# A change to a kernel

A Trainium2 kernel in raw Bass. Each change is traced through the code before it is run; then its result is given, and at the end why.

## The inputs

The reference program's inputs, by name, type and shape:

~~~text
L0_attn_a_hidden_states: float32 [16, 1024, 256]
L0_attn_a_Wq: float32 [256, 256]
L0_attn_a_Wk: float32 [256, 256]
L0_attn_a_Wv: float32 [256, 256]
L0_attn_a_Wb: float32 [256, 4]
L0_attn_a_conv_q_w: float32 [256, 4]
L0_attn_a_conv_k_w: float32 [256, 4]
L0_attn_a_conv_v_w: float32 [256, 4]
L0_attn_a_local_w: float32 [256, 7]
L0_attn_a_mid_w: float32 [256, 25]
L0_attn_a_r_w1: float32 [312, 624]
L0_attn_a_r_b1: float32 [624]
L0_attn_a_r_w2: float32 [624, 16]
L0_attn_a_r_b2: float32 [16]
L0_attn_a_mix_w: float32 [4, 64]
L0_attn_a_onorm_w: float32 [64]
L0_attn_a_Wo: float32 [256, 256]
L0_attn_b_w_qkv: float32 [768, 256]
L0_attn_b_w_out: float32 [256, 256]
L0_ffn_slot_init: float32 [64, 256]
L0_ffn_slot_scale: float32 [64, 1]
L0_ffn_w1: float32 [128, 512]
L0_ffn_b1: float32 [128]
L0_ffn_w2: float32 [64, 128]
L0_ffn_b2: float32 [64]
L0_ffn_gru_wih: float32 [768, 256]
L0_ffn_gru_whh: float32 [768, 256]
L0_ffn_gru_bih: float32 [768]
L0_ffn_gru_bhh: float32 [768]
L0_ffn_wv: float32 [256, 256]
L0_ffn_bv: float32 [256]
L0_ffn_wo: float32 [256, 256]
L0_ffn_bo: float32 [256]
L0_ffn_tau: float32 [1]
~~~

## The kernel

This version passes the check below. Parts that the changes do not touch are left out, as marked.

~~~python
from collections import namedtuple
from contextlib import ExitStack
import numpy as np
import concourse.bass as bass
from concourse import mybir
ALU = mybir.AluOpType
ACT = mybir.ActivationFunctionType
AX = mybir.AxisListType
F32 = mybir.dt.float32
BF16 = mybir.dt.bfloat16
P = 128
SEQS, L, D = 16, 1024, 256
T = L // P
HALVES = D // P
BANK = 512
NB = L // BANK
H, DH = 4, 64
MID, LOCAL = 25, 7
SHIFTS, CG = 4, 32
GROUPS = D // CG
MID_STEPS, LOCAL_STEPS = -(-MID // SHIFTS), -(-LOCAL // SHIFTS)
PAD = SHIFTS * (MID_STEPS - 1)
PATHS = 4
FEATS = 14 * H
# ... lines 25 to 28 left out
EPS = 1e-5
SLOTS, FH, TOPK = 64, 128, 8
# ... lines 31 to 34 left out
CHUNK = 32
BLOCKS = P // CHUNK
def chain_of(eng, sem):
    count = [0]
    def settle(ins):
        count[0] += 1
        ins.then_inc(sem, 1)
        eng.wait_ge(sem, count[0])
    return settle
def bc(ap, n):
    return ap.unsqueeze(len(ap.shape)).to_broadcast(list(ap.shape) + [n])
def named(kind, **things):
# ... lines 47 to 57 stand in the diff
        def sb(name, shape, dt=F32):
            return tmp.enter_context(nc.sbuf_tensor(name, shape, dt))
        taps = sb("su_taps", [P, (MID_STEPS + LOCAL_STEPS) * GROUPS])
# ... lines 61 to 79 left out
        with nc.Block() as block:
# ... lines 81 to 121 left out
            def _(pool):
                nc.gpsimd.memset(mean64[:], 1.0 / SLOTS).then_inc(s.const, 1)
                nc.gpsimd.memset(k.mhalf[:], -0.5).then_inc(s.const, 1)
                nc.gpsimd.memset(k.xn[:, :, D:D + 1], 1.0).then_inc(s.const, 1)
# ... lines 126 to 159 left out
            def _(pe):
# ... lines 161 to 170 left out
                pe.wait_ge(s.back, 1)
# ... lines 172 to 175 left out
                pe.wait_ge(s.back, 2)
# ... lines 177 to 185 left out
                        nc.tensor.matmul(ps[:, 5 + c, 0:D], wv[:, a, c * P:(c + 1) * P], woT[:, a, :],
                                         start=(a == 0), stop=(a == HALVES - 1))
                for a in range(HALVES):
# ... lines 189 to 238 stand in the diff
        return ap.rearrange("p t d -> p (t d)").rearrange("p (a l) -> p a l", a=HALVES)
    vT, acc = channel_major(m.delta_tm), channel_major(m.ev[:])
    sq = [channel_major(m.local_tm), channel_major(m.mid_tm)]
    outs = [m.kT, vT, m.qT]
    AB = 6
    GRAM = (4, 0, 2, 4)
    BETA, SS = slice(0, T * H), (slice(2 * T * H, 3 * T * H), slice(4 * T * H, 5 * T * H))
    with nc.Block() as block:
        @block.gpsimd
        def _(pool):
            nc.gpsimd.memset(pre[:, :, :, 0:3], 0.0).then_inc(s.padded, 1)
            pool.wait_ge(s.padded, 1)
            nc.gpsimd.memset(rep[:, :, 0:PAD + SHIFTS - 1], 0.0).then_inc(s.padded, 1)
        @block.sync
        def _(sp):
            sp.wait_ge(s.padded, 2)
            sp.wait_ge(s.silu, 2 * HALVES)
            for sh in range(SHIFTS):
                for g in range(P // CG):
                    sp.dma_start(rep[CG * sh:CG * (sh + 1), g::P // CG, PAD + sh:PAD + L],
                                 vT[CG * g:CG * (g + 1), :, 0:L - sh]).then_inc(s.rep, 16)
            sp.wait_ge(s.a, T)
            for b in range(BLOCKS):
                part = slice(CHUNK * b, CHUNK * (b + 1))
                sp.dma_start(bounce[0, b].rearrange("g r c -> r g c"),
                             by_blocks(A, P)[part, :, part]).then_inc(s.blocks_out, 16)
            sp.wait_ge(s.rep, 16 * SHIFTS * (P // CG))
            sp.wait_ge(s.blocks_out, 16 * BLOCKS)
        @block.tensor
        def _(pe):
            def to_token_major(i):
                pe.wait_ge(s.silu, HALVES * (i + 1))
                if i == 0:
                    pe.wait_ge(s.a, 6)
                for u in range(T // 2):
                    if i == 1:
                        pe.wait_ge(s.tm, u + 1)
# ... lines 276 to 279 left out
                    last.then_inc(s.turned, 1)
            def sums_of_squares(i):
                for a in range(HALVES):
                    pe.wait_ge(s.squared, HALVES * i + a + 1)
                    for t in range(T):
                        first = SS[i].start + t * H + 2 * a
# ... lines 286 to 295 stand in the diff
                            last = nc.tensor.matmul(ps[:, u % 4, :], w[:, c, a * P:(a + 1) * P],
                                                    k.xnT[:, c, n * BANK:(n + 1) * BANK],
                                                    start=(c == 0), stop=(c == HALVES - 1))
                        last.then_inc(s.proj, 1)
# ... lines 300 to 304 left out
            last.then_inc(s.beta, 1)
            pe.wait_ge(s.tanh, 1)
            sums_of_squares(0)
            pe.wait_ge(s.pre, 3 * HALVES * NB)
            for u in range(T // 2):
                if u == 3:
                    pe.wait_ge(s.a, 2)
                for j in range(2):
                    t = 2 * u + j
                    for h in range(H):
                        part = slice(DH * (h % 2), DH * (h % 2) + DH)
# ... lines 316 to 325 left out
        def _(act):
            def evacuate(i):
                for a in range(HALVES):
                    for n in range(NB):
                        u = (i * HALVES + a) * NB + n
                        act.wait_ge(s.proj, u + 1)
                        if i == 2:
                            act.wait_ge(s.conv, a + 1)
                        nc.scalar.activation(pre[:, i % 2, a, 3 + n * BANK:3 + (n + 1) * BANK], ps[:, u % 4, :],
                                             ACT.Copy).then_inc(s.pre, 1)
            def silu(i):
                for a in range(HALVES):
                    act.wait_ge(s.conv, HALVES * i + a + 1)
                    nc.scalar.activation(outs[i][:, a, :], acc[:, a, :], ACT.Silu).then_inc(s.silu, 1)
            def square(i):
                act.wait_ge(s.silu, HALVES * (2 * i + 1))
                for a in range(HALVES):
                    nc.scalar.activation(sq[i][:, a, :], outs[2 * i][:, a, :], ACT.Square).then_inc(s.squared, 1)
            def to_token_major(i, dst):
                for u in range(T // 2):
# ... lines 346 to 351 stand in the diff
            square(0)
            evacuate(2)
            act.wait_ge(s.beta, 1)
            nc.scalar.activation(m.beta[:], ps[:, AB, BETA], ACT.Tanh, scale=0.5).then_inc(s.tanh, 1)
            silu(1)
# ... lines 357 to 361 left out
        def _(dve):
            settle = chain_of(dve, s.dve)
            def convolve(i, halves=range(HALVES)):
                tap = (1, 2, 0)[i]
                for a in halves:
                    dve.wait_ge(s.pre, (i * HALVES + a + 1) * NB)
                    if i:
                        dve.wait_ge(s.silu, HALVES * (i - 1) + a + 1)
                    src = pre[:, i % 2, a, :]
                    settle(nc.vector.tensor_scalar(acc[:, a, :], src[:, 0:L], k.cw[:, tap, a, 0:1], None, ALU.mult))
                    for j in range(1, 4):
                        ins = nc.vector.scalar_tensor_tensor(acc[:, a, :], src[:, j:j + L], k.cw[:, tap, a, j:j + 1],
                                                             acc[:, a, :], ALU.mult, ALU.add)
                        if j < 3:
# ... lines 376 to 381 stand in the diff
            dve.wait_ge(s.tanh, 1)
            settle(nc.vector.tensor_scalar(m.beta[:], m.beta[:], 0.5, 0.5, ALU.mult, ALU.add))
            dve.wait_ge(s.sums, 1)
            nc.vector.tensor_scalar(m.ss[:, 0, :], ps[:, AB, SS[0]], 1e-12, None, ALU.add).then_inc(s.ss, 1)
            dve.wait_ge(s.ss, 1)
# ... lines 387 to 389 left out
            for half in range(HALVES):
                convolve(2, (half,))
                for u in (2 * half, 2 * half + 1):
                    dve.wait_ge(s.gram, u + 1)
                    for odd in range(2):
                        nc.vector.tensor_tensor(
                            by_blocks(A, P)[:, 2 * u * H + odd:(2 * u + 2) * H:2],
                            ps[:, GRAM[u] + odd, :].rearrange("p (g n) -> p g n", n=P),
                            bc(m.negd[:, 2 * u * H + odd:(2 * u + 2) * H:2], P), ALU.mult).then_inc(s.a, 1)
            dve.wait_ge(s.sums, 2)
            nc.vector.tensor_scalar(m.ss[:, 1, :], ps[:, AB, SS[1]], 1e-12, None, ALU.add)
    clear(nc, s)
def long_convolutions(nc, k, m, rep, TT, bounce, ps, s):
# ... lines 403 to 416 left out
        def _(pool):
            nc.gpsimd.memset(X, 0.0).then_inc(s.zeroed, 1)
            pool.wait_ge(s.zeroed, 1)
            nc.gpsimd.memset(X.rearrange("p i j -> p (i j)")[:, 0:CHUNK * CHUNK:CHUNK + 1], 1.0).then_inc(s.zeroed, 1)
            pool.wait_ge(s.zeroed, 2)
            nc.gpsimd.memset(TT, 0.0).then_inc(s.zeroed, 1)
            pool.wait_ge(s.zeroed, 3)
            nc.gpsimd.memset(Xd[:], 0.0).then_inc(s.zeroed, 1)
            nc.gpsimd.tensor_tensor(m.rn[:], m.ss[:], k.mhalf[:].rearrange("p (i n) -> p i n", i=2),
                                    ALU.pow).then_inc(s.rnorm, 1)
        @block.sync
        def _(sp):
            sp.dma_start(block_a, bounce[0].rearrange("b g r c -> (b g) r c")).then_inc(s.blocks, 16)
            sp.wait_ge(s.inverse, 1)
            sp.dma_start(bounce[1].rearrange("b g r c -> (b g) r c"), X).then_inc(s.inverse_out, 16)
            sp.wait_ge(s.inverse, 2)
            sp.dma_start(bounce[2].rearrange("b g r c -> (b g) r c"), XT).then_inc(s.inverse_out, 16)
            sp.wait_ge(s.inverse_out, 32)
            sp.wait_ge(s.zeroed, 4)
            for b in range(BLOCKS):
                if b < 3:
                    left = CHUNK * (b % 2)
                    sp.dma_start(by_blocks(Xd, 2 * CHUNK)[rows(b), :, left:left + CHUNK],
                                 bounce[1, b].rearrange("g r c -> r g c")).then_inc(s.inverse_in, 16)
                sp.dma_start(by_blocks(TT, P)[rows(b), :, rows(b)],
                             bounce[2, b].rearrange("g r c -> r g c")).then_inc(s.inverse_in, 16)
            sp.wait_ge(s.inverse_in, 16 * (2 * BLOCKS - 1))
# ... lines 444 to 470 left out
        def _(act):
            for c, dst in enumerate((m.mid_tm, m.local_tm)):
                for u in range(4 * c, 4 * c + 4):
                    a, n = units[u][1:]
                    act.wait_ge(s.conv, u + 1)
                    nc.scalar.activation(out_cm(a, n * BANK, BANK), ps[:, u % 4, :].rearrange("p (r d) -> p r d", d=D),
                                         ACT.Copy).then_inc(s.evac, 1)
                if c:
                    act.wait_ge(s.inverse_out, 32)
                for v in range(T // 2):
                    act.wait_ge(s.turned, c * (T // 2) + v + 1)
                    nc.scalar.activation(dst[:, 2 * v:2 * v + 2, :].rearrange("p t d -> p (t d)"),
                                         ps[:, 4 + v, :], ACT.Copy).then_inc(s.tm, 1)
# ... lines 484 to 504 left out
def delta_rule(nc, k, m, A, TT, ps, s):
    Xd = m.delta_tm[:].rearrange("p t (h n) -> p (t h) n", n=2 * CHUNK)
    C, HALF = CHUNK, 2 * CHUNK
# ... lines 508 to 510 left out
    with ExitStack() as tmp:
        def sb(name, shape):
            return tmp.enter_context(nc.sbuf_tensor(name, shape, F32))
# ... lines 514 to 517 left out
        S = sb("dr_s", [P, HALVES, P])
# ... lines 519 to 523 left out
        def bank(b, n, first=0):
            return ps[:, b, first:first + H * n].rearrange("p (h n) -> p h n", h=H)
        y5, x10, t01 = bank(L5, C), bank(L5, C, H * C), bank(L5, HALF, 2 * H * C)
        squares = sb("dr_squares", [P, 2, 6, D])
        with_delta = A[:, 0:4, :].rearrange("p (b t) (n d) -> p b (t n) d", b=2, d=D)
        paths = [m.local_tm, m.mid_tm, m.v_tm]
# ... lines 530 to 532 left out
        at, y6, t6 = bank(AT_T, P), bank(L6, HALF), bank(AT_T, HALF)
# ... lines 534 to 745 left out
def route(nc, k, m, ps, s):
    with ExitStack() as tmp:
        def sb(name, shape):
            return tmp.enter_context(nc.sbuf_tensor(name, shape, F32))
        F = m.feats
        var = sb("ro_var", [P, T, 4 * H])
# ... lines 752 to 759 left out
            def _(act):
                for n in range(NB):
                    act.wait_ge(s.ft_ps, n + 1)
                    nc.scalar.activation(FT[:, n * BANK:(n + 1) * BANK], ps[0:FEATS, n, :], ACT.Copy).then_inc(s.ft, 1)
                for n in range(NB):
                    for c in range(HC):
                        u = n * HC + c
                        rows = P if c < HC - 1 else HLAST
                        act.wait_ge(s.h1_ps, u + 1)
                        nc.scalar.activation(h1T[0:rows, c, n * BANK:(n + 1) * BANK], ps[0:rows, 2 + u % 4, :], ACT.Silu,
                                             bias=k.rb1[0:rows, c:c + 1]).then_inc(s.h1, 1)
                act.wait_ge(s.shifted, 1)
                nc.scalar.activation(lg[:].rearrange("p n c -> p (n c)"), lg[:].rearrange("p n c -> p (n c)"),
                                     ACT.Exp).then_inc(s.exp, 1)
# ... lines 774 to 834 left out
def mix_and_project(nc, k, m, ps, s):
    with ExitStack() as tmp:
        def sb(name, shape):
            return tmp.enter_context(nc.sbuf_tensor(name, shape, F32))
        part = [sb(f"mi_part{i}", [P, T, D]) for i in range(PATHS)]
# ... lines 840 to 842 left out
        paths = [m.local_tm, m.mid_tm, m.delta_tm, m.v_tm]
# ... lines 844 to 849 left out
        mixed, weighted = part[0], part[1]
        with nc.Block() as block:
            @block.gpsimd
            def _(pool):
                nc.gpsimd.tensor_tensor(by_head(part[2]), by_head(paths[2]), weight(2), ALU.mult).then_inc(s.part, 1)
                pool.wait_ge(s.mixed, 1)
                nc.gpsimd.tensor_tensor(weighted[:], mixed[:], k.mixw[:].unsqueeze(1).to_broadcast([P, T, D]),
# ... lines 857 to 862 stand in the diff
                nc.vector.tensor_tensor(by_head(part[0]), by_head(paths[0]), weight(0), ALU.mult)
                settle(nc.vector.tensor_tensor(by_head(part[1]), by_head(paths[1]), weight(1), ALU.mult))
                nc.vector.tensor_tensor(part[0][:], part[0][:], part[1][:], ALU.add)
                settle(nc.vector.tensor_tensor(by_head(part[3]), by_head(paths[3]), weight(3), ALU.mult))
                settle(nc.vector.tensor_tensor(part[0][:], part[0][:], part[3][:], ALU.add))
                dve.wait_ge(s.part, 1)
                nc.vector.tensor_tensor(mixed[:], part[0][:], part[2][:], ALU.add).then_inc(s.mixed, 1)
                dve.wait_ge(s.square, 1)
                settle(nc.vector.tensor_reduce(ms[:, 0, :], by_head(sq), AX.X, ALU.add))
                settle(nc.vector.tensor_scalar(ms[:, 0, :], ms[:, 0, :], 1.0 / DH, EPS, ALU.mult, ALU.add))
                nc.vector.reciprocal(ms[:, 2, :], ms[:, 0, :]).then_inc(s.sq_free, 1)
                dve.wait_ge(s.square, 2)
                settle(nc.vector.tensor_reduce(ms[:, 1, :], by_head(sq), AX.X, ALU.add))
                dve.wait_ge(s.sq_free, 1)
                settle(nc.vector.tensor_tensor(ms[:, 1, :], ms[:, 1, :], ms[:, 2, :], ALU.mult))
                settle(nc.vector.tensor_scalar(ms[:, 1, :], ms[:, 1, :], 1.0 / DH, EPS, ALU.mult, ALU.add))
                nc.vector.tensor_tensor(ms[:, 2, :], ms[:, 1, :], ms[:, 0, :], ALU.mult).then_inc(s.scale_in, 1)
                dve.wait_ge(s.scale, 1)
                for u in range(T // 2):
                    rows = slice(2 * u * H, (2 * u + 2) * H)
                    nc.vector.tensor_tensor(by_head(part[2])[:, rows], by_head(weighted)[:, rows], bc(ms[:, 3, rows], DH),
                                            ALU.mult).then_inc(s.normed, 1)
# ... lines 885 to 894 stand in the diff
                nc.scalar.activation(flat(sq), flat(mixed), ACT.Square).then_inc(s.square, 1)
                act.wait_ge(s.weighted, 1)
                act.wait_ge(s.sq_free, 1)
                nc.scalar.activation(flat(sq), flat(weighted), ACT.Square).then_inc(s.square, 1)
                for n in range(NB):
                    act.wait_ge(s.turned, HALVES * n + 1)
                    nc.scalar.activation(oT[:, 0, n * BANK:(n + 1) * BANK], ps[:, HALVES * n, :], ACT.Copy).then_inc(s.ot0, 1)
            @block.tensor
            def _(pe):
                for n in range(NB):
                    for a in range(HALVES):
                        for i in range(BANK // P):
                            t = n * (BANK // P) + i
                            pe.wait_ge(s.normed, t // 2 + 1)
                            last = nc.tensor.transpose(ps[:, HALVES * n + a, i * P:(i + 1) * P],
                                                       part[2][:, t, a * P:(a + 1) * P], k.ident[:])
                        last.then_inc(s.turned, 1)
                for t in range(T):
                    n = t // (BANK // P)
                    pe.wait_ge(s.ot0, n + 1)
                    pe.wait_ge(s.ot1, n + 1)
                    for a in range(HALVES):
                        last = nc.tensor.matmul(ps[:, 4 + t // 2, (t % 2) * D:(t % 2 + 1) * D], oT[:, a, t * P:(t + 1) * P],
                                                k.wo[:, a, :], start=(t % 2 == 0 and a == 0), stop=(a == HALVES - 1),
                                                skip_group_check=True)
# ... lines 920 to 926 stand in the diff
        hT = sb(f"{tag}_ht", [FH, L])
        lg = sb(f"{tag}_lg", [P, T, SLOTS])
# ... lines 929 to 939 left out
        memT = sb(f"{tag}_memt", [P, HALVES, SLOTS])
        values = sb(f"{tag}_values", [SLOTS, D])
# ... lines 942 to 948 stand in the diff
                    last.then_inc(s.h_ps, 1)
                for t in range(T):
# ... lines 951 to 953 left out
                last.then_inc(s.logits, 1)
# ... lines 955 to 959 left out
                for n in range(NB):
# ... lines 961 to 963 left out
                    last.then_inc(s.at_ps, 1)
# ... lines 965 to 987 left out
                last.then_inc(s.values_ps, 1)
                pe.wait_ge(s.values, 1)
                for t in range(T):
                    pe.wait_ge(s.alphat, t // (BANK // P) + 1)
                    last = nc.tensor.matmul(ps[:, t // 2, (t % 2) * D:(t % 2 + 1) * D], alphaT[:, t * P:(t + 1) * P],
                                            values[:], start=(t % 2 == 0), stop=True, skip_group_check=True)
                    if t % 2:
# ... lines 995 to 1000 stand in the diff
                                         bias=k.hbias[:, 0:1]).then_inc(s.h, 1)
                act.wait_ge(s.shifted, 1)
                nc.scalar.activation(alpha[:].rearrange("p t n -> p (t n)"), alpha[:].rearrange("p t n -> p (t n)"),
                                     ACT.Exp).then_inc(s.exp, 1)
                for n in range(NB):
                    act.wait_ge(s.at_ps, n + 1)
                    nc.scalar.activation(alphaT[:, n * BANK:(n + 1) * BANK], ps[0:SLOTS, 4 + n, :],
                                         ACT.Copy).then_inc(s.alphat, 1)
                act.wait_ge(s.rz_in, 1)
                nc.scalar.activation(rz[:], rz[:], ACT.Tanh, scale=0.5).then_inc(s.rz, 1)
                act.wait_ge(s.n_in, 1)
                nc.scalar.activation(new[:], new[:], ACT.Tanh).then_inc(s.n, 1)
# ... lines 1013 to 1018 stand in the diff
                settle(nc.vector.tensor_scalar(lg[:], lg[:], k.invtau[:, 0:1], None, ALU.mult))
                for t in range(T):
                    last = nc.vector.max(top[:, t, :], lg[:, t, :])
                settle(last)
                nc.vector.tensor_tensor(alpha[:], lg[:], top[:, :, 0:1].to_broadcast([P, T, SLOTS]),
                                        ALU.subtract).then_inc(s.shifted, 1)
# ... lines 1025 to 1028 left out
                dve.wait_ge(s.exp, 1)
# ... lines 1030 to 1040 left out
                nc.vector.tensor_tensor(rz[:], ps[0:SLOTS, 0, :], k.grz[:], ALU.add).then_inc(s.rz_in, 1)
# ... lines 1042 to 1046 left out
                nc.vector.tensor_tensor(new[:], ps[0:SLOTS, 1, 0:D], mem[:], ALU.add).then_inc(s.n_in, 1)
                dve.wait_ge(s.n, 1)
                settle(nc.vector.tensor_tensor(mem[:], k.hs[:], new[:], ALU.subtract))
                settle(nc.vector.tensor_tensor(mem[:], mem[:], rz[:, D:2 * D], ALU.mult))
                nc.vector.tensor_tensor(mem[:], mem[:], new[:], ALU.add).then_inc(s.mem, 1)
                dve.wait_ge(s.memt_ps, 1)
# ... lines 1053 to 1068 stand in the diff
NBUF = 3
RING = 3
STEPS = [(n, kt) for n in range(NB) for kt in range((n + 1) * (BANK // P))]
# ... lines 1072 to 1075 left out
RATIO = float(AD) ** -0.5
def softmax_attention(nc, k, ps, s, stacked):
    with ExitStack() as tmp:
        def sb(name, shape, dt=F32):
            return tmp.enter_context(nc.sbuf_tensor(name, shape, dt))
        qs = sb("sa_qs", [P, NBUF, GH, L], BF16)
        ks = sb("sa_ks", [P, NBUF, GH, L], BF16)
# ... lines 1083 to 1089 left out
        with ExitStack() as early:
# ... lines 1091 to 1200 left out
            with nc.Block() as block:
                @block.gpsimd
                def _(pool):
                    for u in range(2 * HALVES * NB):
                        i, a, n = u // (HALVES * NB), u // NB % HALVES, u % NB
                        cols = slice(n * BANK, (n + 1) * BANK)
                        pool.wait_ge(s.second, u + 1)
                        nc.gpsimd.tensor_tensor(parts[i][:, 2, a, cols], rest[:, u % 2, :], parts[i][:, 1, a, cols],
                                                ALU.subtract).then_inc(s.third, 1)
                    pool.wait_ge(s.third, 2 * HALVES * NB)
                    nc.gpsimd.memset(va[:, :, :, AD:AD + 1], 1.0).then_inc(s.const, 1)
                    pool.wait_ge(s.const, 1)
# ... lines 1213 to 1220 stand in the diff
                            last = nc.tensor.matmul(ps[:, u % 4, :], k.wqkvT[:, c, i * D + a * P:i * D + (a + 1) * P],
                                                    k.xnT[:, c, n * BANK:(n + 1) * BANK],
# ... lines 1223 to 1248 left out
                    turn_sums_pe(pe, AG - 1, 1)
                @block.scalar
                def _(act):
# ... lines 1252 to 1257 stand in the diff
                            nc.scalar.activation(part(u, 0), ps[:, u % 4, :], ACT.Copy).then_inc(s.first, 1)
                        if u:
                            act.wait_ge(s.rest, u)
                            nc.scalar.activation(part(u - 1, 1), rest[:, (u - 1) % 2, :], ACT.Copy).then_inc(s.second, 1)
                    for u in range(T // 2):
                        act.wait_ge(s.v_ps, u + 1)
                        nc.scalar.activation(va[:, 2 * u:2 * u + 2, :, 0:AD],
                                             ps[:, 4 + u, :].rearrange("p (t h d) -> p t h d", t=2, h=AH),
                                             ACT.Copy).then_inc(s.v_out, 1)
                    act.wait_ge(s.third, 2 * HALVES * NB)
                    for g in range(AG):
                        for st, (n, kt) in enumerate(STEPS):
                            off = max(0, kt * P - n * BANK)
                            gs = g * len(STEPS) + st
                            if gs >= 2:
                                act.wait_ge(s.sums, gs - 1)
                            for j in range(GH):
                                act.wait_ge(s.scores, gs * GH + j + 1)
                                nc.scalar.activation(pt[:, st % 2, j, off:BANK], ps[:, RING + j, off:BANK], ACT.Exp,
                                                     scale=RATIO).then_inc(s.exp, 1)
# ... lines 1278 to 1283 stand in the diff
                        if u >= 2:
                            dve.wait_ge(s.third, u - 1)
                        nc.vector.tensor_tensor(rest[:, u % 2, :], ps[:, u % 4, :],
                                                parts[i][:, 0, a, n * BANK:(n + 1) * BANK], ALU.subtract).then_inc(s.rest, 1)
# ... lines 1288 to 1332 left out
        with nc.Block() as block:
            @block.tensor
            def _(pe):
                for n in range(NB):
                    for a in range(HALVES):
# ... lines 1338 to 1340 left out
                        last.then_inc(s.turned, 1)
                for t in range(T):
                    n = t // (BANK // P)
                    pe.wait_ge(s.ot0, n + 1)
                    pe.wait_ge(s.ot1, n + 1)
# ... lines 1346 to 1352 left out
            def _(act):
                for n in range(NB):
                    act.wait_ge(s.turned, HALVES * n + 1)
# ... lines 1356 to 1384 stand in the diff
            return ctx.enter_context(nc.sbuf_tensor(name, shape, dt))
        ps = ctx.enter_context(nc.psum_tensor("ps", [P, 8, BANK], F32))
        k = named(
# ... lines 1388 to 1394 left out
            ident=sb("ident", [P, P]), identb=sb("identb", [P, 4 * P], BF16),
# ... lines 1396 to 1398 left out
            b2=sb("b2", [P, SLOTS]), wihT=sb("wihT", [P, HALVES, 3 * D]), hs=sb("hs", [SLOTS, D]),
            hbias=sb("hbias", [FH, 1]), grz=sb("grz", [SLOTS, 2 * D]), hn=sb("hn", [SLOTS, D]),
# ... lines 1401 to 1446 stand in the diff
    def lags(w, taps, steps):
        padded = np.zeros((D, SHIFTS * steps), w.dtype)
        padded[:, :taps] = w[:, ::-1]
        return padded.reshape(GROUPS, CG, steps, SHIFTS).transpose(3, 1, 2, 0).reshape(P, steps * GROUPS)
    def rows(v, n):
        return np.broadcast_to(v.reshape(1, -1), (n, v.size))
    i, j = np.arange(P)[:, None], np.arange(P)[None, :]
    order = (0, 2, 6, 1, 3, 7, 8, 10, 12, 4, 5, 9, 11, 13)
# ... lines 1455 to 1461 stand in the diff
        "Wo": a(own + "Wo"), "onorm": np.tile(a(own + "onorm_w"), P // DH)[:, None],
        "mixw": rows(a(own + "mix_w"), P),
        "rw1": a(own + "r_w1")[feature_rows], "rb1": a(own + "r_b1"), "rw2": a(own + "r_w2"), "rb2": rows(a(own + "r_b2"), P),
        "ident": np.eye(P, dtype=np.float32),
        "identb": np.tile(np.eye(P, dtype=np.float32), (1, 4)),
# ... lines 1467 to 1489 left out
~~~

## The check

Each version is built for the chip and then run in the instruction-level simulator with its race detector on. The run must end, and the outputs must be finite and agree with the reference within bounds. A version can fail by a data race, a semaphore race, a deadlock, NaN or inf, wrong values, a read of memory that it has not written, or a refusal by the build. The simulator fills memory that was never written with NaN and refuses most reads of bytes that still belong to an earlier tile.

## Change 1, to the kernel above

~~~diff
--- before.py
+++ after.py
@@ -47,11 +47,16 @@
     return namedtuple(kind, things)(**things)
 def by_blocks(ap, n):
     return ap[:].rearrange("p t (h n) -> p (t h) n", n=n)
-def sems(nc, ctx, prefix, names):
-    return named("Semaphores", **{n: ctx.enter_context(nc.semaphore(f"{prefix}_{n}")) for n in names.split()})
+def sems(nc, ctx, prefix, names, common=()):
+    own = {n: ctx.enter_context(nc.semaphore(f"{prefix}_{n}")) for n in names.split()}
+    return named("Semaphores", **own, **{n: x for n, x in zip(COMMON.split(), common)})
 def clear(nc, s):
-    nums = [x.num for x in s]
-    nc.sync.sem_clear(range(min(nums), max(nums) + 1))
+    nums = sorted(x.num for x in s)
+    first = nums[0]
+    for here, after in zip(nums, nums[1:] + [None]):
+        if after != here + 1:
+            nc.sync.sem_clear(range(first, here + 1))
+            first = after
     nc.all_engine_barrier()
 def setup(nc, w, k, ps, s):
     with ExitStack() as tmp:
@@ -189,50 +194,69 @@
                     last = nc.tensor.matmul(ps[0:SLOTS, 7, 0:D], bvb[:, a, :], woT[:, a, :],
                                             start=(a == 0), stop=(a == HALVES - 1))
                 last.then_inc(s.pe, 1)
-def layer_norm(nc, k, ps, s, x, load=None):
+def norm_statistics(nc, k, s, settle, x, u):
+    pair = slice(2 * u, 2 * u + 2)
+    for t in (2 * u, 2 * u + 1):
+        last = nc.vector.bn_stats(k.stats[:, t, :], x[:, t, :])
+    settle(last)
+    for t in (2 * u, 2 * u + 1):
+        last = nc.vector.bn_aggr(k.mv[:, t, :], k.stats[:, t, :])
+    settle(last)
+    nc.vector.tensor_scalar(k.vare[:, pair], k.mv[:, pair, 1], EPS, None, ALU.add).then_inc(s.var, 1)
+def inverse_deviations(nc, k, s, pool):
+    for u in range(T // 2):
+        pair = slice(2 * u, 2 * u + 2)
+        pool.wait_ge(s.var, u + 1)
+        nc.gpsimd.tensor_tensor(k.rstd[:, pair], k.vare[:, pair], k.mhalf[:, 0:2], ALU.pow).then_inc(s.rstd, 1)
+def normalise(nc, k, s, dve, x, u):
+    dve.wait_ge(s.rstd, u + 1)
+    for t in (2 * u, 2 * u + 1):
+        nc.vector.tensor_scalar(k.xn[:, t, 0:D], x[:, t, :], k.mv[:, t, 0:1], k.rstd[:, t:t + 1],
+                                ALU.subtract, ALU.mult)
+def add_and_normalise(nc, k, s, dve, settle, out):
+    for u in range(T // 2):
+        dve.wait_ge(s.out, u + 1)
+        xs = k.x1[:, 2 * u:2 * u + 2, :].rearrange("p t d -> p (t d)")
+        settle(nc.vector.tensor_tensor(xs, xs, out(u), ALU.add))
+        norm_statistics(nc, k, s, settle, k.x1, u)
+        if u:
+            normalise(nc, k, s, dve, k.x1, u - 1)
+    normalise(nc, k, s, dve, k.x1, T // 2 - 1)
+def turn_normed_pe(nc, k, ps, s):
+    for n in range(NB):
+        for a in range(HALVES):
+            for i in range(BANK // P):
+                last = nc.tensor.transpose(ps[:, 4 + HALVES * n + a, i * P:(i + 1) * P],
+                                           k.xn[:, n * (BANK // P) + i, a * P:(a + 1) * P], k.ident[:])
+            last.then_inc(s.xn_turned, 1)
+def turn_normed_act(nc, k, ps, s, act):
+    for n in range(NB):
+        act.wait_ge(s.xn_turned, HALVES * n + 1)
+        nc.scalar.activation(k.xnT[:, 0, n * BANK:(n + 1) * BANK], ps[:, 4 + HALVES * n, :], ACT.Copy).then_inc(s.xn0, 1)
+def turn_normed_dve(nc, k, ps, s, dve):
+    for n in range(NB):
+        dve.wait_ge(s.xn_turned, HALVES * n + 2)
+        nc.vector.tensor_copy(k.xnT[:, 1, n * BANK:(n + 1) * BANK], ps[:, 4 + HALVES * n + 1, :]).then_inc(s.xn1, 1)
+def first_norm(nc, k, s, io):
     with nc.Block() as block:
-        if load is not None:
-            @block.sync
-            def _(sp):
-                sp.dma_start(x[:], load).then_inc(s.x_in, 16)
+        @block.scalar
+        def _(act):
+            act.wait_ge(io.loaded, 16)
+            act.wait_ge(io.stored, 16)
+            nc.scalar.activation(k.x1[:].rearrange("p t d -> p (t d)"), k.x0[:].rearrange("p t d -> p (t d)"), ACT.Copy)
         @block.vector
         def _(dve):
             settle = chain_of(dve, s.dve)
-            if load is not None:
-                dve.wait_ge(s.x_in, 16)
-            for t in range(T):
-                last = nc.vector.bn_stats(k.stats[:, t, :], x[:, t, :])
-            settle(last)
-            for t in range(T):
-                last = nc.vector.bn_aggr(k.mv[:, t, :], k.stats[:, t, :])
-            settle(last)
-            nc.vector.tensor_scalar(k.vare[:], k.mv[:, :, 1], EPS, None, ALU.add).then_inc(s.var, 1)
-            dve.wait_ge(s.rstd, 1)
-            for t in range(T):
-                nc.vector.tensor_scalar(k.xn[:, t, 0:D], x[:, t, :], k.mv[:, t, 0:1], k.rstd[:, t:t + 1],
-                                        ALU.subtract, ALU.mult).then_inc(s.xn, 1)
-            for n in range(NB):
-                dve.wait_ge(s.turned, HALVES * n + 2)
-                nc.vector.tensor_copy(k.xnT[:, 1, n * BANK:(n + 1) * BANK], ps[:, HALVES * n + 1, :])
+            dve.wait_ge(io.loaded, 16)
+            for u in range(T // 2):
+                norm_statistics(nc, k, s, settle, k.x0, u)
+                if u:
+                    normalise(nc, k, s, dve, k.x0, u - 1)
+            normalise(nc, k, s, dve, k.x0, T // 2 - 1)
         @block.gpsimd
         def _(pool):
-            pool.wait_ge(s.var, 1)
-            nc.gpsimd.tensor_tensor(k.rstd[:], k.vare[:], k.mhalf[:, 0:T], ALU.pow).then_inc(s.rstd, 1)
-        @block.tensor
-        def _(pe):
-            for n in range(NB):
-                for a in range(HALVES):
-                    for i in range(BANK // P):
-                        t = n * (BANK // P) + i
-                        pe.wait_ge(s.xn, t + 1)
-                        last = nc.tensor.transpose(ps[:, HALVES * n + a, i * P:(i + 1) * P],
-                                                   k.xn[:, t, a * P:(a + 1) * P], k.ident[:])
-                    last.then_inc(s.turned, 1)
-        @block.scalar
-        def _(act):
-            for n in range(NB):
-                act.wait_ge(s.turned, HALVES * n + 1)
-                nc.scalar.activation(k.xnT[:, 0, n * BANK:(n + 1) * BANK], ps[:, HALVES * n, :], ACT.Copy)
+            inverse_deviations(nc, k, s, pool)
+    nc.sync.sem_clear(range(io.loaded.num, io.stored.num + 1))
     clear(nc, s)
 def project_and_convolve(nc, k, m, rep, pre, A, bounce, ps, s):
     def channel_major(ap):
@@ -286,10 +310,14 @@
                         last = nc.tensor.matmul(ps[:, AB, first:first + 2], sq[i][:, a, t * P:(t + 1) * P], k.ones2[:],
                                                 start=False, stop=True, skip_group_check=True)
                 last.then_inc(s.sums, 1)
+            turn_normed_pe(nc, k, ps, s)
             for i, w in enumerate((k.wk, k.wv, k.wq)):
                 for a in range(HALVES):
                     for n in range(NB):
                         u = (i * HALVES + a) * NB + n
+                        if u < NB:
+                            pe.wait_ge(s.xn0, n + 1)
+                            pe.wait_ge(s.xn1, n + 1)
                         if u >= 4:
                             pe.wait_ge(s.pre, u - 3)
                         for c in range(HALVES):
@@ -346,6 +374,7 @@
                     act.wait_ge(s.turned, i * (T // 2) + u + 1)
                     nc.scalar.activation(dst[:, 2 * u:2 * u + 2, :].rearrange("p t d -> p (t d)"), ps[:, u, :],
                                          ACT.Copy).then_inc(s.tm, 1)
+            turn_normed_act(nc, k, ps, s, act)
             evacuate(0)
             evacuate(1)
             silu(0)
@@ -376,6 +405,7 @@
                             settle(ins)
                         else:
                             ins.then_inc(s.conv, 1)
+            turn_normed_dve(nc, k, ps, s, dve)
             dve.wait_ge(s.padded, 1)
             convolve(0)
             convolve(1)
@@ -857,6 +887,7 @@
                                         ALU.mult).then_inc(s.weighted, 1)
                 pool.wait_ge(s.scale_in, 1)
                 nc.gpsimd.tensor_tensor(ms[:, 3, :], ms[:, 2, :], k.mhalf[:, 0:T * H], ALU.pow).then_inc(s.scale, 1)
+                inverse_deviations(nc, k, s, pool)
             @block.vector
             def _(dve):
                 settle = chain_of(dve, s.dve)
@@ -885,10 +916,7 @@
                 for n in range(NB):
                     dve.wait_ge(s.turned, HALVES * n + 2)
                     nc.vector.tensor_copy(oT[:, 1, n * BANK:(n + 1) * BANK], ps[:, HALVES * n + 1, :]).then_inc(s.ot1, 1)
-                for u in range(T // 2):
-                    dve.wait_ge(s.out, u + 1)
-                    nc.vector.tensor_tensor(k.x1[:, 2 * u:2 * u + 2, :].rearrange("p t d -> p (t d)"),
-                                            k.x1[:, 2 * u:2 * u + 2, :].rearrange("p t d -> p (t d)"), ps[:, 4 + u, :], ALU.add)
+                add_and_normalise(nc, k, s, dve, settle, lambda u: ps[:, 4 + u, :])
             @block.scalar
             def _(act):
                 act.wait_ge(s.mixed, 1)
@@ -920,7 +948,7 @@
                     if t % 2:
                         last.then_inc(s.out, 1)
     clear(nc, s)
-def slot_ffn(nc, k, ps, s, tag, store=None):
+def slot_ffn(nc, k, ps, s, tag, io=None, store=None, load=None):
     with ExitStack() as tmp:
         def sb(name, shape):
             return tmp.enter_context(nc.sbuf_tensor(name, shape, F32))
@@ -942,7 +970,10 @@
         with nc.Block() as block:
             @block.tensor
             def _(pe):
+                turn_normed_pe(nc, k, ps, s)
                 for n in range(NB):
+                    pe.wait_ge(s.xn0, n + 1)
+                    pe.wait_ge(s.xn1, n + 1)
                     for c in range(HALVES):
                         last = nc.tensor.matmul(ps[:, n, :], k.w1x[:, c, :], k.xnT[:, c, n * BANK:(n + 1) * BANK],
                                                 start=(c == 0), stop=(c == HALVES - 1))
@@ -995,6 +1026,7 @@
                         last.then_inc(s.out, 1)
             @block.scalar
             def _(act):
+                turn_normed_act(nc, k, ps, s, act)
                 for n in range(NB):
                     act.wait_ge(s.h_ps, n + 1)
                     nc.scalar.activation(hT[:, n * BANK:(n + 1) * BANK], ps[:, n, :], ACT.Gelu,
@@ -1013,6 +1045,7 @@
             @block.vector
             def _(dve):
                 settle = chain_of(dve, s.dve)
+                turn_normed_dve(nc, k, ps, s, dve)
                 dve.wait_ge(s.logits, 1)
                 settle(nc.vector.tensor_tensor(lg[:], ps[:, 2, :].rearrange("p (t n) -> p t n", t=T),
                                                k.b2[:].unsqueeze(1).to_broadcast([P, T, SLOTS]), ALU.add))
@@ -1053,16 +1086,23 @@
                 nc.vector.tensor_copy(memT[:].rearrange("p a n -> p (a n)"), ps[:, 6, 0:HALVES * SLOTS]).then_inc(s.memt, 1)
                 dve.wait_ge(s.values_ps, 1)
                 nc.vector.tensor_tensor(values[:], ps[0:SLOTS, 7, 0:D], k.bvo[:], ALU.add).then_inc(s.values, 1)
-                for u in range(T // 2):
-                    dve.wait_ge(s.out, u + 1)
-                    xs = k.x1[:, 2 * u:2 * u + 2, :].rearrange("p t d -> p (t d)")
-                    nc.vector.tensor_tensor(xs, xs, ps[:, u, :], ALU.add).then_inc(s.x_out, 1)
-            if store is not None:
+                if store is None:
+                    add_and_normalise(nc, k, s, dve, settle, lambda u: ps[:, u, :])
+                else:
+                    for u in range(T // 2):
+                        dve.wait_ge(s.out, u + 1)
+                        xs = k.x1[:, 2 * u:2 * u + 2, :].rearrange("p t d -> p (t d)")
+                        nc.vector.tensor_tensor(xs, xs, ps[:, u, :], ALU.add).then_inc(s.x_out, 1)
+            if store is None:
+                @block.gpsimd
+                def _(pool):
+                    inverse_deviations(nc, k, s, pool)
+            else:
                 @block.sync
                 def _(sp):
+                    sp.dma_start(k.x0[:], load).then_inc(io.loaded, 16)
                     sp.wait_ge(s.x_out, T // 2)
-                    sp.dma_start(store, k.x1[:]).then_inc(s.stored, 16)
-                    sp.wait_ge(s.stored, 16)
+                    sp.dma_start(store, k.x1[:]).then_inc(io.stored, 16)
     clear(nc, s)
 GH = 4
 AG = AH // GH
@@ -1213,8 +1253,12 @@
                     nc.gpsimd.memset(ks[NCOMB * AD:QROWS], 1.0).then_inc(s.const, 1)
                 @block.tensor
                 def _(pe):
+                    turn_normed_pe(nc, k, ps, s)
                     for u in range(2 * HALVES * NB):
                         i, a, n = u // (HALVES * NB), u // NB % HALVES, u % NB
+                        if u < NB:
+                            pe.wait_ge(s.xn0, n + 1)
+                            pe.wait_ge(s.xn1, n + 1)
                         if u >= 4:
                             pe.wait_ge(s.rest, u - 3)
                         for c in range(HALVES):
@@ -1252,6 +1296,7 @@
                     def part(u, which):
                         i, a, n = u // (HALVES * NB), u // NB % HALVES, u % NB
                         return parts[i][:, which, a, n * BANK:(n + 1) * BANK]
+                    turn_normed_act(nc, k, ps, s, act)
                     for u in range(2 * HALVES * NB + 1):
                         if u < 2 * HALVES * NB:
                             act.wait_ge(s.qk_ps, u + 1)
@@ -1278,6 +1323,7 @@
                 @block.vector
                 def _(dve):
                     settle = chain_of(dve, s.dve)
+                    turn_normed_dve(nc, k, ps, s, dve)
                     for u in range(2 * HALVES * NB):
                         i, a, n = u // (HALVES * NB), u // NB % HALVES, u % NB
                         dve.wait_ge(s.first, u + 1)
@@ -1356,29 +1402,59 @@
                     nc.scalar.activation(oT[:, 0, n * BANK:(n + 1) * BANK], ps[:, HALVES * n, :], ACT.Copy).then_inc(s.ot0, 1)
             @block.vector
             def _(dve):
+                settle = chain_of(dve, s.out_dve)
                 for n in range(NB):
                     dve.wait_ge(s.turned, HALVES * n + 2)
                     nc.vector.tensor_copy(oT[:, 1, n * BANK:(n + 1) * BANK], ps[:, HALVES * n + 1, :]).then_inc(s.ot1, 1)
-                for u in range(T // 2):
-                    dve.wait_ge(s.out, u + 1)
-                    xs = k.x1[:, 2 * u:2 * u + 2, :].rearrange("p t d -> p (t d)")
-                    nc.vector.tensor_tensor(xs, xs, ps[:, 4 + u, :], ALU.add)
+                add_and_normalise(nc, k, s, dve, settle, lambda u: ps[:, 4 + u, :])
+            @block.gpsimd
+            def _(pool):
+                inverse_deviations(nc, k, s, pool)
         nc.sync.sem_clear(range(stacked[0].num, stacked[-1].num + 1))
         clear(nc, s)
-LN_SEMS = "x_in dve var rstd xn turned"
+COMMON = "dve var rstd xn_turned xn0 xn1"
 SEMS = {
-    "ln": LN_SEMS,
-    "su": "loaded all_in const dve prepared hs pe back",
-    "pc": "padded proj pre conv silu beta tanh turned tm squared sums ss gram a blocks_out rep dve",
-    "lc": "conv evac turned tm zeroed rnorm blocks inverse inverse_out inverse_in dve",
-    "dr": "zeroed products square summed d_products d_square d_summed at_ps at5 at6 y5_ps z x_ps x10 t01 t23 y6_ps y6 t_ps t6 kq attn ks r u_ps u s_ps state o o_out dve",
-    "ro": "feats ft_ps ft h1_ps h1 logits shifted exp dve",
-    "mi": "part mixed weighted scale_in scale square sq_free normed turned ot0 ot1 out dve",
+    "io": "loaded stored",
+    "ln": "",
+    "su": "loaded all_in const prepared hs pe back",
+    "pc": "padded proj pre conv silu beta tanh turned tm squared sums ss gram a blocks_out rep",
+    "lc": "conv evac turned tm zeroed rnorm blocks inverse inverse_out inverse_in",
+    "dr": "zeroed products square summed d_products d_square d_summed at_ps at5 at6 y5_ps z x_ps x10 t01 t23 y6_ps y6 t_ps t6 kq attn ks r u_ps u s_ps state o o_out",
+    "ro": "feats ft_ps ft h1_ps h1 logits shifted exp",
+    "mi": "part mixed weighted scale_in scale square sq_free normed turned ot0 ot1 out",
     "ff": "h_ps h logits shifted exp alpha gathered at_ps alphat gi git_ps git gates rz_in rz n_in n mem memt_ps memt "
-          "values_ps values out x_out stored dve",
+          "values_ps values out x_out",
     "sa": "const first second third rest qk_ps v_ps v_out ring_ready ring_free nm m_parts m_rows scores exp sums o_out "
-          "turned ot0 ot1 out dve",
+          "turned ot0 ot1 out out_dve",
 }
+def sequence(nc, k, ps, s, stacked, bounce, store, load):
+    with ExitStack() as first:
+        def sf(name, shape):
+            return first.enter_context(nc.sbuf_tensor(name, shape, F32))
+        paths = sf("paths", [P, PATHS, T, D])
+        m = named(
+            "DeltaTensors",
+            kT=sf("kT", [P, HALVES, L]), qT=sf("qT", [P, HALVES, L]),
+            paths=paths, local_tm=paths[:, 0], mid_tm=paths[:, 1], v_tm=paths[:, 2], delta_tm=paths[:, 3],
+            feats=k.xn[:, :, 0:FEATS],
+            k_tm=sf("k_tm", [P, T, D]), ev=k.x0,
+            beta=sf("beta", [P, T * H]), ss=sf("ss", [P, 2, T * H]),
+            rn=sf("rn", [P, 2, T * H]), negd=sf("negd", [P, T * H]), e=sf("e", [P, T * H]),
+            prob=sf("prob", [P, T * H, PATHS]))
+        first_norm(nc, k, s["ln"], s["io"])
+        with ExitStack() as inner:
+            pre = inner.enter_context(nc.sbuf_tensor("pre", [P, 2, HALVES, 3 + L], F32))
+            TT = pre[:].rearrange("p i a l -> p (i a l)")[:, 0:T * H * P].rearrange("p (t n) -> p t n", t=T)
+            A = inner.enter_context(nc.sbuf_tensor("A", [P, T, H * P], F32))
+            with nc.sbuf_tensor("rep", [P, GROUPS, PAD + L], F32) as rep:
+                project_and_convolve(nc, k, m, rep, pre, A, bounce, ps, s["pc"])
+                long_convolutions(nc, k, m, rep, TT, bounce, ps, s["lc"])
+            delta_rule(nc, k, m, A, TT, ps, s["dr"])
+        route(nc, k, m, ps, s["ro"])
+        mix_and_project(nc, k, m, ps, s["mi"])
+    slot_ffn(nc, k, ps, s["ff"], "ffa")
+    softmax_attention(nc, k, ps, s["sa"], stacked)
+    slot_ffn(nc, k, ps, s["ff"], "ffb", s["io"], store=store, load=load)
 def build(nc, w, y):
     with ExitStack() as ctx:
         def sb(name, shape, dt=F32):
@@ -1401,46 +1477,28 @@
             bihn=sb("bihn", [SLOTS, D]), wvo=sb("wvo", [P, HALVES, D]), bvo=sb("bvo", [SLOTS, D]),
             wqkvT=sb("wqkvT", [P, HALVES, 3 * D]), woutT=sb("woutT", [P, HALVES, D]),
             mhalf=sb("mhalf", [P, 2 * T * H]),
-            x1=sb("x1", [P, T, D]), xn=sb("xn", [P, T, D + 1]), xnT=sb("xnT", [P, HALVES, L]),
+            x0=sb("x0", [P, T, D]), x1=sb("x1", [P, T, D]), xn=sb("xn", [P, T, D + 1]), xnT=sb("xnT", [P, HALVES, L]),
             stats=sb("stats", [P, T, 6]), mv=sb("mv", [P, T, 2]), vare=sb("vare", [P, T]), rstd=sb("rstd", [P, T]),
         )
-        s = {n: sems(nc, ctx, n, names) for n, names in SEMS.items()}
+        common = sems(nc, ctx, "all", COMMON)
+        s = {n: sems(nc, ctx, n, names, () if n == "io" else common) for n, names in SEMS.items()}
         stacked = [ctx.enter_context(nc.semaphore(f"sa_stacked{g}")) for g in range(AG)]
-        x_view = w["x"].rearrange("b (t p) d -> b p t d", p=P)
+        next_x_view = w["x"].rearrange("b (t p) d -> b p t d", p=P)
         y_view = y.rearrange("b (t p) d -> b p t d", p=P)
         bounce = nc.dram_tensor("bounce", [3, BLOCKS, T * H, CHUNK, CHUNK], F32, kind="Internal").ap()
         setup(nc, w, k, ps, s["su"])
+        with nc.Block() as block:
+            @block.sync
+            def _(sp):
+                sp.dma_start(k.x0[:], next_x_view[SEQS - 1]).then_inc(s["io"].loaded, 16)
+                sp.sem_inc(s["io"].stored, 16)
         with nc.Fori(0, SEQS) as b:
-            with ExitStack() as first:
-                def sf(name, shape):
-                    return first.enter_context(nc.sbuf_tensor(name, shape, F32))
-                paths = sf("paths", [P, PATHS, T, D])
-                m = named(
-                    "DeltaTensors",
-                    kT=sf("kT", [P, HALVES, L]), qT=sf("qT", [P, HALVES, L]),
-                    paths=paths, local_tm=paths[:, 0], mid_tm=paths[:, 1], v_tm=paths[:, 2], delta_tm=paths[:, 3],
-                    feats=k.xn[:, :, 0:FEATS],
-                    k_tm=sf("k_tm", [P, T, D]), ev=sf("ev", [P, T, D]),
-                    beta=sf("beta", [P, T * H]), ss=sf("ss", [P, 2, T * H]),
-                    rn=sf("rn", [P, 2, T * H]), negd=sf("negd", [P, T * H]), e=sf("e", [P, T * H]),
-                    prob=sf("prob", [P, T * H, PATHS]))
-                layer_norm(nc, k, ps, s["ln"], k.x1, load=x_view[b])
-                with ExitStack() as inner:
-                    pre = inner.enter_context(nc.sbuf_tensor("pre", [P, 2, HALVES, 3 + L], F32))
-                    TT = pre[:].rearrange("p i a l -> p (i a l)")[:, 0:T * H * P].rearrange("p (t n) -> p t n", t=T)
-                    A = inner.enter_context(nc.sbuf_tensor("A", [P, T, H * P], F32))
-                    with nc.sbuf_tensor("rep", [P, GROUPS, PAD + L], F32) as rep:
-                        project_and_convolve(nc, k, m, rep, pre, A, bounce, ps, s["pc"])
-                        long_convolutions(nc, k, m, rep, TT, bounce, ps, s["lc"])
-                    delta_rule(nc, k, m, A, TT, ps, s["dr"])
-                route(nc, k, m, ps, s["ro"])
-                mix_and_project(nc, k, m, ps, s["mi"])
-            layer_norm(nc, k, ps, s["ln"], k.x1)
-            slot_ffn(nc, k, ps, s["ff"], "ffa")
-            layer_norm(nc, k, ps, s["ln"], k.x1)
-            softmax_attention(nc, k, ps, s["sa"], stacked)
-            layer_norm(nc, k, ps, s["ln"], k.x1)
-            slot_ffn(nc, k, ps, s["ff"], "ffb", store=y_view[b])
+            sequence(nc, k, ps, s, stacked, bounce, y_view[b], next_x_view[b])
+        with nc.Block() as block:
+            @block.sync
+            def _(sp):
+                sp.wait_ge(s["io"].loaded, 16)
+                sp.wait_ge(s["io"].stored, 16)
 def laid_out(inputs):
     def a(name):
         return np.asarray(inputs[name])
@@ -1455,7 +1513,7 @@
     feature_rows = np.concatenate([np.arange(D)] + [D + n * H + np.arange(H) for n in order])
     own, ffn = "L0_attn_a_", "L0_ffn_"
     out = {
-        "x": a(own + "hidden_states"), "Wq": a(own + "Wq"), "Wk": a(own + "Wk"), "Wv": a(own + "Wv"), "Wb": a(own + "Wb"),
+        "x": np.roll(a(own + "hidden_states"), -1, axis=0), "Wq": a(own + "Wq"), "Wk": a(own + "Wk"), "Wv": a(own + "Wv"), "Wb": a(own + "Wb"),
         "cw": np.stack([a(own + f"conv_{n}_w") for n in "qkv"]),
         "taps": np.concatenate([lags(a(own + "mid_w"), MID, MID_STEPS), lags(a(own + "local_w"), LOCAL, LOCAL_STEPS)], 1),
         "eye32": np.tile(np.eye(CG, dtype=np.float32), (SHIFTS, 1)),
~~~

### Trace

1. The diff, in order.
   - `sems` takes shared handles. `clear` now clears runs of consecutive numbers.
   - `layer_norm` is split into helpers: per-pair statistics, pow on Pool, `normalise`, and transposes into banks 4..7 with copies to `k.xnT`.
   - `first_norm` waits on `io.loaded` and `io.stored`, copies `x0` to `x1`, normalises, and clears the io pair.
   - `project_and_convolve`, `slot_ffn` and `softmax_attention` start with the turning of `k.xn`, using `xn_turned`, `xn0`, `xn1`.
   - The mix, the first FFN and the attention output end in `add_and_normalise`, using `var`, `rstd` and a `settle` chain.
   - The second FFN loads the next `x0` and stores `x1` without waiting.
   - `ev` becomes `k.x0`. The host rolls `x` by -1. A block before the loop primes the io pair and one after it drains it.

2. Semaphore handles. `common` is a namedtuple in the order of `COMMON`, so `zip(COMMON.split(), common)` pairs each name correctly. "ln" owns nothing and gets six; "io" gets `()` and owns two. "sa" has `turned` beside `xn_turned`, so no names clash. In `clear`, take numbers 2..7 and 20..30: at 7, `after` is 20, so range(2, 8) is cleared and `first` becomes 20; at 30, `after` is None, so range(20, 31) is cleared. Other sections' semaphores are untouched, and the io pair is in none of these lists.

3. Are shared counters used twice between clears? In "sa" the first block's `settle` counts on `s.dve` and the output block's on `s.out_dve`, so a count restarting at 1 does not meet an old value. There `xn_turned`, `xn0`, `xn1` serve only the first block and `var`, `rstd` only the last. In "ff" each is used at most once per call. In "mi" one `settle` continues through the added work. Every count starts at 0, as each section ends in `clear` with its barrier.

4. Statistics by hand. For u=0 `bn_stats` covers t=0,1 and `settle` waits; `bn_aggr` runs and `settle` waits; `vare[:, 0:2]` is written and `var` becomes 1. Pool waits for 1, writes `rstd[:, 0:2]`, and `rstd` becomes 1. For u=1 the vector queue repeats on t=2,3, then `normalise(0)` waits `rstd >= 1`. For u=3 `var` is 4, `normalise(2)` waits for 3 and the final one for 4. Both pointer scalars of `normalise` are fp32: `mv` was settled by the chain and `rstd` is covered by the wait. The Trainium skill's VectorE page warns that consecutive vector instructions do not protect a read after write; the add into `x1` is also settled before its `bn_stats`. No cycle exists, since Pool needs only `var`.

5. Transposes. PE fills bank 4 (`xn_turned` 1), 5 (2), 6 (3), 7 (4). ScalarE waits 1 and reads bank 4, then waits 3 and reads 6. VectorE waits 2 and reads 5, then waits 4 and reads 7. No reader enters a bank that PE is still filling, and the two readers use different banks, which the skill's PSUM page requires.

6. Consumers of `xnT`. In projection u=0 has n=0 and waits both for 1; u=1 has n=1 and waits both for 2. At u=2 (a=1, n=0) everything is already present. In the FFN each n waits n+1 before the bank n matmul; in attention `u < NB` gives the same waits. ScalarE and VectorE do their turning first on their queues, before waiting for `proj`, `h_ps` or `qk_ps`, so PE cannot be blocked by them in a circle.

7. Could old or new users of banks 4..7 collide with the copies? `AB = 6`, the Gram banks, `at_ps` at 4 + n and `v_ps` at 4 + u all follow PE's waits for `xn0`, `xn1` at 2. Do transposes leave has_written bits that harm `start=False` sums in bank 6? The FFN's `mem` transposes had already written columns of bank 6 in earlier iterations of the passing code, so stale set bits were already the normal input there. The beta matmuls that open bank 6 are left out; nothing printed makes that input new.

8. Does anyone overwrite `k.xn` while PE now reads it inside projection? `m.feats` aliases it. Among the printed writers in that block are those to `pre`, `rep`, `acc`, `outs`, `sq`, `A`, `beta`, `ss`; none goes to `feats`. At the other end, the mix normalises into `k.xn` after `route` has ended. In the FFN the rewrite follows `out`, which follows `values`, `mem` and the gather. Column D is never touched, so its setup ones survive.

9. `x0` across a sequence. `first_norm` reads it on ScalarE and VectorE. After its closing barrier `acc` uses the bytes as `ev`. The load in "ffb" comes several barriers after the delta and mix sections, and neither FFN nor attention names `x0`. It raises `io.loaded`, which `first_norm` of the same iteration cleared. The next `first_norm` waits 16 on both reading engines.

10. `x1` across the loop edge. The store reads `x1` and its wait in "ffb" is gone. The next write of `x1` is the ScalarE copy in `first_norm`, behind `act.wait_ge(io.stored, 16)`. VectorE there writes only stats, `mv`, `vare` and `xn`. The block ends before the io clear, so both full 16s were observed first, and `clear` puts a barrier behind it. For b=0 `sem_inc(..., 16)` supplies `stored`; for b=15 the final block waits for both transfers.

11. Indices. Rolled row i holds x[i+1 mod 16]. The priming load takes row 15, which is x[0]. Iteration 7 loads row 7, x[8], for iteration 8; iteration 15 loads x[0], unused. Each y[b] therefore comes from x[b].

12. Operands and space. Pool touches SBUF only, with [P,2] operands. PE's fp32 transposes go to PSUM. `x0` is 8 × 256 × 4 = 8192 bytes; in the delta scope it replaces `ev` exactly. FFN and attention grow by 8 KiB, and their totals cannot be formed from the printed lines. Neither the FFN block nor the attention output block prints an earlier gpsimd body that the new one would duplicate.

13. Weighing. The riskiest new access is the ScalarE write of `x1` while the previous store may be in flight; the wait on `io.stored` closes it. The `x0` reload is closed by `io.loaded` and the section barriers. Remaining doubt lies in the 8 KiB in attention and in left-out bank 6 lines. The forecast is a pass.

Verdict before the run: it passes the check (chance of passing: 83 in 100).

### Result

The version failed with a data race.

~~~text
RaceCondition: Single-core race (core 0)
READ(stats) without proper synchronization with prior op WRITE(stats) which is DVE instruction #22, but this READ is only synchronized with DVE instructions through #21.
Prior Instruction I-219 : DVE BNStats wait:S[io_loaded]>=16 out=[dt.float32@stats_set:[[48, 128], [1, 6]]] in=[dt.float32@x0_set:[[2048, 128], [1, 256]]] 
Current Instruction I-222 : DVE BNStatsAggregate wait:S[all_dve]>=1 out=[dt.float32@mv_set:[[16, 128], [1, 2]]] in=[dt.float32@stats_set:[[48, 128], [1, 6]]] 
~~~

## Trying a fix

I-219 is the first `bn_stats` of `first_norm`, DVE instruction #22. I-222, the `bn_aggr` that reads `stats`, waits `all_dve` >= 1, which `settle` takes from the second `bn_stats`; yet the detector grants synchronisation only through #21. So the count already stood at 1 or more. `setup` printed to its last line ends at `last.then_inc(s.pe, 1)` with no `clear`, contrary to step 3. Its `dve` was private before; the new dict passes `common` to "su" too, so its chain (in left-out lines, likely through #21) raises `all_dve`, and `first_norm` restarts at 1. The repair can keep setup's count off the shared handle. A private `dve` does so; clearing there would rest on left-out final waits. The other printed sections drawing on `common` end in `clear`.

~~~diff
--- before.py
+++ after.py
@@ -1417,5 +1417,5 @@
     "io": "loaded stored",
     "ln": "",
-    "su": "loaded all_in const prepared hs pe back",
+    "su": "loaded all_in const dve prepared hs pe back",
     "pc": "padded proj pre conv silu beta tanh turned tm squared sums ss gram a blocks_out rep",
     "lc": "conv evac turned tm zeroed rnorm blocks inverse inverse_out inverse_in",
@@ -1482,5 +1482,5 @@
         )
         common = sems(nc, ctx, "all", COMMON)
-        s = {n: sems(nc, ctx, n, names, () if n == "io" else common) for n, names in SEMS.items()}
+        s = {n: sems(nc, ctx, n, names, () if n in ("io", "su") else common) for n, names in SEMS.items()}
         stacked = [ctx.enter_context(nc.semaphore(f"sa_stacked{g}")) for g in range(AG)]
         next_x_view = w["x"].rearrange("b (t p) d -> b p t d", p=P)
~~~

"su" again owns exactly its seven old names and `dve`, so `all_dve` is 0 when `first_norm` starts and its first wait needs the second `bn_stats`. One more semaphore is used, still fewer than before the change, and withholding `common` avoids a duplicate keyword. The build already got through to simulation, so space is settled. The race stopped the run early, so a later fault in the loop edge, bank 6 or the new gpsimd blocks could still show. Chance of passing: 87 in 100.

The patched version passed the check.

The pass confirms that setup's use of the shared `dve` set off the race; a chip was not used. The patch cures it: setup's count has its own semaphore again, at the cost of one handle and no added order. A `clear` ending `setup` is another place. Not all of "The other printed sections drawing on `common` end in `clear`" can be checked: the ends of `long_convolutions`, `delta_rule` and `route` are left out.

## Why change 1 failed

The deciding rule comes from the code: a chain that counts from 0 needs its semaphore at 0. Before the change, setup and the norm had separate `dve` semaphores, so setup's leftover harmed nothing.

A chip would likely be harmed (not run). With a leftover of 1 or more, the wait for 2 before `vare` can be met by the `bn_stats` increment, so `mv` is read directly behind its writer. The Trainium skill's VectorE page says that DRAIN does not make such a read safe. The first `bn_stats` has a second one before its reader, a spacing that the page measured as clean.

The trace in hindsight. Step 3 failed: "Every count starts at 0, as each section ends in `clear` with its barrier." That was assumed for `setup`. The step listed reuse in "sa", "ff" and "mi" but never visited the pair "su" then "ln", which the `SEMS` hunk joins by moving `dve` into `COMMON`.

Step 4 rested on that zero: its "`settle` waits" is false in the first run of `first_norm`, so the reads of `stats` by `bn_aggr`, and of `mv` for `vare`, were not settled. Its remark on the add into `x1` stands, since `first_norm` ends in a `clear` before any such add.

Step 2 is also loose. "Other sections' semaphores are untouched" does not hold for the six shared ones, which the `clear` of any section that receives them resets. Step 13 placed the risk in `x1` and missed the shared counter. The forecast of a pass was wrong for the change as made; the patched version passed.

To carry over. When private semaphores become shared, list every section that receives the handle, one-time setup included, and find what sets the count back to 0 after each one that raises it, before accepting that a chain counting from 0 starts at 0.
